# A change to a kernel

A Trainium2 kernel in raw Bass for eight cores. Each change is traced through the code before it is run; then its result is given, and at the end why.

## The inputs

From the reference program:

~~~python
kernel_name = 'mk_hybrid_d1_jaxref_1024_317c5b'
~~~

The reference program's inputs, by name, type and shape, before any split over the cores:

~~~text
L0_attn_a_x: float32 [8, 2048, 1024]
L0_attn_a_q_proj_weight: float32 [1024, 1024]
L0_attn_a_k_proj_weight: float32 [1024, 1024]
L0_attn_a_v_proj_weight: float32 [1024, 1024]
L0_attn_a_o_proj_weight: float32 [1024, 1024]
L0_attn_b_Wq: float32 [1024, 1024]
L0_attn_b_Wv: float32 [1024, 1024]
L0_attn_b_Wg: float32 [1024, 1024]
L0_attn_b_Wo: float32 [1024, 1024]
L0_attn_b_beta: float32 [16]
L0_attn_b_ln_gamma: float32 [1024]
L0_attn_b_ln_beta: float32 [1024]
L0_ffn_gw1: float32 [256, 1024]
L0_ffn_gb1: float32 [256]
L0_ffn_gw2: float32 [8, 256]
L0_ffn_gb2: float32 [8]
L0_ffn_qWm: float32 [1024, 1024]
L0_ffn_qU: float32 [8, 1024, 16]
L0_ffn_qS: float32 [8, 16]
L0_ffn_qV: float32 [8, 16, 1024]
L0_ffn_qb: float32 [1024]
L0_ffn_kWm: float32 [1024, 1024]
L0_ffn_kU: float32 [8, 1024, 16]
L0_ffn_kS: float32 [8, 16]
L0_ffn_kV: float32 [8, 16, 1024]
L0_ffn_kb: float32 [1024]
L0_ffn_vWm: float32 [1024, 1024]
L0_ffn_vU: float32 [8, 1024, 16]
L0_ffn_vS: float32 [8, 16]
L0_ffn_vV: float32 [8, 16, 1024]
L0_ffn_vb: float32 [1024]
L0_ffn_oWm: float32 [1024, 1024]
L0_ffn_oU: float32 [8, 1024, 16]
L0_ffn_oS: float32 [8, 16]
L0_ffn_oV: float32 [8, 16, 1024]
L0_ffn_ob: float32 [1024]
~~~

## The kernel

This version passes the check below. Parts that the changes do not touch are left out, as marked.

~~~python
import numpy as np
import ml_dtypes
import concourse.bass as bass
import concourse.mybir as mybir
from concourse.bass_utils import run_bass_kernel_spmd
F32 = mybir.dt.float32
BF16 = mybir.dt.bfloat16
AF = mybir.ActivationFunctionType
ALU = mybir.AluOpType
AX = mybir.AxisListType
D = 1024
T = 2048
ND = 8
NT = 16
NP = 8
DH = 64
CH = 512
EPS = 1e-5
ASCALE = float(DH) ** -0.5
NRING = 6
FFN = ("f1", "f2")
class Grp:
    def __init__(self, kind, L, args, n, w, by="v"):
        self.kind, self.L, self.args = kind, L, args
        self.n, self.w, self.by = n, w, by
        self.f = self.rel = self.bank = None
        self.before = None
class Cyc:
    def __init__(self, g, tk, last):
        self.g, self.tk, self.last = g, tk, last
        self.tiles = []
        self.pv = self.dn = None
class Att:
    def __init__(self, L, h, p, n):
        self.L, self.h, self.p = L, h, p
        self.n = n
        self.gi = None
class Plan:
    def __init__(self):
        self.steps = []
        self.at = {}
        self.nf = self.nv = self.na = 0
        self.nt = self.ncy = self.nd = self.ng = 0
        self.tick = 0
        self.later = []
        self.banks = [7]
        self.turn = 0
        self.bank_user = {}
        self.cnt = {}
        self.raws = {}
        self.norms = []
    def step(self, *a):
        self.steps.append(a)
    def count(self, name, key=None, n=1):
        self.cnt[name] = self.cnt.get(name, 0) + n
        if key is not None:
            self.at[key] = self.cnt[name]
        return self.cnt[name]
    def delay(self, d, key, *a):
        self.later.append((self.tick + d, key, a))
    def flush(self, upto=None, key=None):
        keep = []
        for due, k, a in self.later:
            if (upto is not None and due <= upto) or (key is not None and k == key):
                self.special(a)
            else:
                keep.append((due, k, a))
        self.later = keep
    def special(self, a):
        if a[0] == "neg":
            self.count("neg", ("neg",) + a[1:])
        elif a[0] == "rs":
            self.count("rs", ("rs",) + a[1:])
        elif a[0] == "ln2":
            self.count("ln2", ("ln2",) + a[1:])
        self.step(*a)
    def advance(self):
        self.tick += 1
        self.flush(upto=self.tick)
    def begin(self, grp):
        bank = self.banks[self.turn % len(self.banks)]
        self.turn += 1
        grp.bank = bank
        grp.before = self.bank_user.get(bank)
        self.bank_user[bank] = grp
        self.nf += 1
        grp.f = self.nf
        self.at[("f", grp.kind, grp.L) + grp.args] = grp.f
    def atoms(self, grp, i0, i1):
        if i0 == 0:
            if grp.kind == "T":
                self.flush(key=("ln", grp.L, grp.args[0]))
            self.begin(grp)
        self.step("F", grp, i0, i1)
        if i1 == grp.n:
            if grp.by == "v":
                self.nv += 1
                grp.rel = self.nv
                self.at[("v", grp.kind, grp.L) + grp.args] = grp.rel
            else:
                self.na += 1
                grp.rel = self.na
                self.at[("a", grp.kind, grp.L) + grp.args] = grp.rel
            self.step("fe", grp)
            self.after(grp)
    def after(self, grp):
        L, k, a = grp.L, grp.kind, grp.args
# ... lines 108 to 111 left out
            self.count("sq", ("sqq", L) + a)
            self.step("sq", L, "Q", a[0], a[1], a[2])
        elif k == "NQ":
            self.delay(1, ("neg", L) + a, "neg", L, a[0], a[1])
        elif k == "O" and a[1] == 1:
            t = a[0]
            self.step("xs", L, t)
# ... lines 119 to 133 left out
        elif k in ("EK", "EQ", "EO") and a[-1] == 1:
            self.raw_next(L, grp.rel)
    def raw_next(self, L, rel):
        if self.raws[L]:
            self.step("rl", L, self.raws[L].pop(0), rel)
    def xl(self, L, t):
        if L in FFN:
            self.count("ob", ("ob", L, t))
        self.step("xl", L, t)
    def norm(self, L, t):
        self.count("ln1", ("ln1", L, t))
        self.step("ln1", L, t)
        self.delay(1, ("ln", L, t), "rs", L, t)
        self.delay(2, ("ln", L, t), "ln2", L, t)
    def dense(self, items):
        for it in items:
            if isinstance(it, Grp):
                self.atoms(it, 0, it.n)
                self.advance()
            else:
                self.do(it)
    def do(self, st):
        self.step(*st)
    def snap(self):
        return (self.nf, self.nv, self.na)
def build_plan():
    P = Plan()
    def o_items(L, tiles, by="v"):
        out = []
        for i, t in enumerate(tiles):
            if t == 0:
                out += [("xl", L, x) for x in range(3)]
            out += [Grp("O", L, (t, 0), ND, 1.0), Grp("O", L, (t, 1), ND, 1.0)]
            if L != "f2" and i > 0:
                out.append(Grp("T", L, (tiles[i - 1],), ND, 0.35, by))
        if L != "f2":
            out.append(Grp("T", L, (tiles[-1],), ND, 0.35, by))
        return out
    def kq_items(L, h, p, k_ch):
        out = []
        if L in FFN:
            if k_ch:
                out += [Grp("EK", L, (p, i), 4, 0.35) for i in range(2)]
            out += [Grp("EQ", L, (h, p, i), 4, 0.35) for i in range(2)]
        elif (h, p) != (1, NP - 1):
            nx = (h, p + 1) if p + 1 < NP else (1, 0)
            out += [("wl", L, "K") + nx, ("wl", L, "Q") + nx]
        ks = [Grp("K", L, (p, ch), ND, 1.0) for ch in k_ch]
        qs = [Grp("Q", L, (h, p, cl), ND, 1.0) for cl in range(2)]
        nk = [Grp("NK", L, (p, ch // 2), 2, 1.0) for ch in k_ch[::2]]
        nq = Grp("NQ", L, (h, p), 2, 1.0)
        for g in nk + [nq]:
            P.at[("nid", g.kind, L) + g.args] = len(P.norms)
            P.norms.append(g)
        if len(ks) == 4:
            out += ks[:3] + [nk[0], ks[3], qs[0], nk[1], qs[1], nq]
        elif len(ks) == 2:
            out += ks + [qs[0], nk[0], qs[1], nq]
        else:
            out += qs + [nq]
        return out
    def do(st):
        if st[0] == "xl":
            P.xl(st[1], st[2])
        elif st[0] == "wl":
            P.count("wl" + st[2], st)
            P.step("wl", st)
        else:
            P.step(*st)
    P.do = do
    def attention(L, h, jobs):
        P.banks, P.turn = [7], 0
# ... lines 206 to 232 left out
        for items, by in jobs:
# ... lines 234 to 236 left out
                 for k in range(len(cyc))]
        done_w = 0.0
        credit = 0.0
        qi, ai = 0, 0
        def fill(k, must):
            nonlocal qi, ai, done_w, credit
            while qi < len(queue):
                it, by, early = queue[qi]
                if not isinstance(it, Grp):
                    P.do(it)
                    qi += 1
                    continue
                if credit <= 0 and not must:
                    return
                if it.kind == "Q" and k < early:
                    return
                a1 = it.n if must else min(it.n, ai + max(1, int(credit / it.w + 0.999)))
                P.atoms(it, ai, a1)
                credit -= (a1 - ai) * it.w
                done_w += (a1 - ai) * it.w
                ai = a1
                if ai == it.n:
                    qi, ai = qi + 1, 0
                    return
        pend = []
        def close(c):
            P.step("PV", c)
            pend.append(c)
            if len(pend) == 2 or c.last:
                P.nd += 1
                for x in pend:
                    x.dn = P.nd
                P.step("D", list(pend))
                pend.clear()
            if c.last:
                P.step("ge", c.g, c)
                P.count("cx", ("cx", L, h, c.g.p))
                P.step("gn", c.g)
        for k, c in enumerate(cyc):
            P.step("S", c)
            P.step("E", c)
# ... lines 278 to 296 left out
                fill(k, True)
            P.advance()
        close(cyc[-1])
        while qi < len(queue):
            fill(len(cyc), True)
    P.banks, P.turn = [7, 0, 1, 2, 3], 0
    do(("wl", "a", "V", 0, 0))
# ... lines 304 to 307 left out
    def do_x(st):
        if st[0] == "norm":
            P.norm("x", st[1])
        else:
            do(st)
    P.do = do_x
    items = [("norm", 0)]
# ... lines 315 to 318 left out
    P.flush(upto=P.tick + 5)
    jobs = []
# ... lines 321 to 330 left out
    P.flush(upto=P.tick + 5)
    jobs = []
# ... lines 333 to 337 left out
    P.flush(upto=P.tick + 5)
    def tail(L):
        P.banks, P.turn = [7, 0, 1, 2, 3], 0
        P.step("att_off", P.nt, P.nv)
        P.dense(o_items(L, list(range(8, NT)), "a"))
        P.flush(upto=P.tick + 5)
    def ffn(L):
        seq = [x for p in range(NP) for x in (("K", 0, p), ("Q", 0, p))] + [("Q", 1, 0)]
        for p in range(1, NP):
            seq.append(("Q", 1, p))
            if p <= 4:
                seq += [("O", 2 * p - 2), ("O", 2 * p - 1)]
        P.raws[L] = seq
        P.step("f_load", L, P.ncy, P.nd)
        P.count("lr", ("lr", L))
        P.count("gl", ("gl", L))
        for key in ("Uv", "Uk", "Uq", ("V", 0), ("V", 1), ("V", 2)):
            P.step("rl", L, key, 0)
        if L == "f1":
            tail("a")
        else:
            b_tail()
        P.count("gate", ("gate", L))
        P.step("gate", L, P.nv, P.na, P.ng)
        for key in (("V", 3), ("V", 4), ("V", 5)):
            P.step("rl", L, key, 0)
        items = []
        for blk in range(ND):
            items += [Grp("EV", L, (blk, j), 1, 1.0) for j in range(2)]
        for m in range(NT):
            items += [Grp("V", L, (m, j), ND, 1.0) for j in range(2)]
        items += kq_items(L, 0, 0, (0, 1, 2, 3))
        P.dense(items)
        P.flush(upto=P.tick + 5)
        jobs = []
        for p in range(1, NP):
            jobs.append((kq_items(L, 0, p, (0, 1, 2, 3)), p))
        jobs.append((kq_items(L, 1, 0, ()), NP))
        attention(L, 0, jobs)
        P.flush(upto=P.tick + 5)
        jobs = []
        P.count("ol", ("ol", L))
        P.step("o_load", L)
        eo = []
        for blk in range(ND):
            eo.append([Grp("EO", L, (blk, j), 1, 1.0) for j in range(2)])
        for p in range(1, NP):
            its = kq_items(L, 1, p, ())
            if p <= 4:
                its += eo[2 * p - 2] + eo[2 * p - 1]
            jobs.append((its, p))
        jobs.append((o_items(L, list(range(8))), NP))
        attention(L, 1, jobs)
        P.flush(upto=P.tick + 5)
# ... lines 392 to 395 left out
        P.banks, P.turn = [7, 0, 1, 2, 3, 4, 5, 6], 0
# ... lines 397 to 420 left out
    def b_tail():
        P.dense(o_items("b", list(range(12, NT)), "a"))
        P.flush(upto=P.tick + 5)
# ... lines 424 to 428 left out
def _mk_consts():
    identb = np.eye(128, dtype=np.float32).astype(ml_dtypes.bfloat16)
    ones = np.ones((128, 128), dtype=ml_dtypes.bfloat16)
    p = np.arange(128)[:, None]
    f = np.arange(128)[None, :]
    tri = (f >= p).astype(np.float32)
    tri2 = np.concatenate([tri, tri], axis=1).astype(ml_dtypes.bfloat16)
    selp = np.zeros((128, 8), dtype=np.float32)
    for q in range(128):
        selp[q, q // 16] = 1.0
    return dict(IDENTB=identb, ONES=ones, TRI=tri2, SELP=selp)
ARENA = {"x": ("XB", None), "a": ("XA", "XB"), "f1": ("XB", "XA"),
         "b": ("XA", "XB"), "f2": ("XB", "XA")}
NEXT = {"x": "a", "a": "f1", "f1": "b", "b": "f2"}
SRC = {"x": "xin", "a": "xin", "f1": "Xs", "b": "Xs", "f2": "Xs"}
DST = {"a": "Xs", "f1": "Xs", "b": "Xs", "f2": "y"}
class Eng:
    def __init__(self, eng):
        self.e = eng
        self.seen = {}
    def wait_ge(self, sem, v):
        if v and v > self.seen.get(sem.name, 0):
            self.seen[sem.name] = v
            self.e.wait_ge(sem, v)
def build_program():
    nc = bass.Bass("TRN2", target_bir_lowering=False)
    P = build_plan()
    at = P.at
    dr = {}
    def din(name, shape, dtype=F32):
        dr[name] = nc.dram_tensor(name, shape, dtype, kind="ExternalInput")
# ... lines 460 to 483 left out
    dr["y"] = nc.dram_tensor("y", [T, D], F32, kind="ExternalOutput")
    dr["Xs"] = nc.dram_tensor("Xs", [T, D], F32, kind="Internal")
    def sb(name, shape, dt):
        return nc.alloc_sbuf_tensor(name, shape, dt)
    XA = sb("XA", [128, 16384], BF16)
    XB = sb("XB", [128, 16384], BF16)
    KT = sb("KT", [128, 16384], BF16)
    VT = sb("VT", [128, 16384], BF16)
    W1 = sb("W1", [128, 8192], BF16)
    ARE = {"XA": XA, "XB": XB}
    IDENTB = sb("IDENTBs", [128, 128], BF16)
    ONES = sb("ONESs", [128, 128], BF16)
    TRI = sb("TRIs", [128, 256], BF16)
    SELP = sb("SELPs", [128, 8], F32)
    CST = sb("CST", [128, 64], F32)
    FBQ, FBK = CST[:, 0:8], CST[:, 8:16]
    GB1, GB2 = CST[:, 16:18], CST[:, 18:26]
    FS = CST[:, 26:30]
    BETA, GAM, BET = CST[:, 30:38], CST[:, 38:46], CST[:, 46:54]
    EPSC = CST[:, 54:55]
    GW2 = sb("GW2s", [128, 16], F32)
    LAM = sb("LAM", [128, 8], F32)
    NGAM = sb("NGAM", [128, 8], F32)
    CAR = sb("CAR", [128, 8], F32)
    SM = sb("SM", [128, 96], F32)
    NEGC = sb("NEGC", [128, 16], F32)
    KMX = sb("KMX", [128, 32], F32)
    PRT = sb("PRT", [128, 128], F32)
    STT = [sb(f"STT{i}", [128, 12], F32) for i in range(2)]
    MV = [sb(f"MV{i}", [128, 2], F32) for i in range(2)]
    RSD = [sb(f"RSD{i}", [128, 2], F32) for i in range(2)]
    MISC = sb("MISC", [128, 29 * 1024], BF16)
    mo = [0]
    def misc(n):
        a = MISC[:, mo[0]:mo[0] + n]
        mo[0] += n
        return a
    RING = [misc(1024) for _ in range(NRING)]
    QT = [misc(1024) for _ in range(2)]
    KS = misc(1024)
    QS = misc(1024)
    RAWB = [misc(2048) for _ in range(2)]
    RAW = [a.bitcast(F32) for a in RAWB]
    LVT = {x: misc(1024) for x in "kqv"}
    LU = {x: misc(1024) for x in "kqv"}
    LVT["o"], LU["o"] = LVT["v"], LU["v"]
    SQ = misc(2048)
    DN = misc(1024).bitcast(F32)
    PVF = [misc(1024).bitcast(F32) for _ in range(2)]
    RB = [misc(1024).bitcast(F32) for _ in range(2)]
    OB = misc(2048).bitcast(F32)
# ... lines 535 to 537 left out
    VB = MISC[:, 4096:6144].bitcast(F32)
    YB = [[MISC[:, i * 4096 + d * 512:i * 4096 + (d + 1) * 512] for d in range(ND)]
          for i in range(2)]
    YQ = [MISC[:, 8192 + d * 512:8192 + (d + 1) * 512] for d in range(ND)]
    ST = [MISC[:, 12288 + i * 1024:12288 + (i + 1) * 1024].bitcast(F32) for i in range(2)]
    BM = [MISC[:, 14336 + i * 1024:14336 + (i + 1) * 1024].bitcast(F32) for i in range(4)]
    Z1 = [MISC[:, 18432 + i * 1024:18432 + (i + 1) * 1024].bitcast(F32) for i in range(2)]
    GT = [[VT[:, 8192 + i * 4096 + d * 512:8192 + i * 4096 + (d + 1) * 512]
           for d in range(ND)] for i in range(2)]
    BW = {"bv": KT[:, 0:8192], "bq": KT[:, 8192:16384], "bg": VT[:, 0:8192]}
    PSD = [nc.alloc_psum_tensor(f"psd{i}", [128, 1024], F32) for i in range(2)]
    PSX = [nc.alloc_psum_tensor(f"psx{i}", [128, 512], F32) for i in range(4)]
    BK = [PSD[0][:, 0:512], PSD[0][:, 512:1024], PSD[1][:, 0:512], PSD[1][:, 512:1024],
          PSX[0][:], PSX[1][:], PSX[2][:], PSX[3][:]]
    PVB = [BK[4], BK[5]]
    DENB = BK[6]
    def xcol(name, dt, t0, n):
        o = (t0 // 1024) * 8192 + dt * 1024 + t0 % 1024
        return ARE[name][:, o:o + n]
    def xt(L, dt, t0, n):
        return xcol(ARENA[L][0], dt, t0, n)
    def ctx(L, dt, t0, n):
        return xcol(ARENA[L][1], dt, t0, n)
    def xo(L, t):
        base = (8192 if L == "x" else 0) + (t % 3) * 2048
        return ARE[ARENA[L][0]][:, base:base + 2048].bitcast(F32)
    def xn(L, t):
        base = (8192 if L == "x" else 0) + 6144 + (t % 2) * 1024
        return ARE[ARENA[L][0]][:, base:base + 1024]
    sem = nc.alloc_semaphore
    sSC, sPV, sDN, sFL = sem("t_score"), sem("t_pv"), sem("t_den"), sem("t_grp")
    aEX, aNG, aRS, aGE, aYQ, aGT, aBS = (sem("s_exp"), sem("s_neg"), sem("s_rstd"), sem("s_grp"),
                                         sem("s_ysq"), sem("s_gate"), sem("s_bst"))
    vFE, vGE, vCX, vLN, vXN, vPR, vGT, vBS, vBA, vSF = (
        sem("v_grp"), sem("v_pvout"), sem("v_ctx"), sem("v_stat"), sem("v_xn"), sem("v_pool"),
# ... lines 573 to 575 left out
    dXS = [sem(f"d_xs{i}") for i in range(3)]
    dRW = [sem(f"d_raw{i}") for i in range(6)]
    dWL = {"V": sem("d_wv"), "O": sem("d_wo"), "K": [sem("d_wk0"), sem("d_wk1")],
           "Q": [sem("d_wq0"), sem("d_wq1")]}
    dCO, dLR, dOL, dGL = sem("d_const"), sem("d_lr"), sem("d_ol"), sem("d_gl")
    dBW = [sem(f"d_bw{d}") for d in range(ND)]
    sGA = sem("t_gate")
    aLM = sem("s_lam")
    aSF = sem("s_self")
    consts = [(IDENTB[:], "IDENTB"), (ONES[:], "ONES"), (TRI[:], "TRI"), (SELP[:], "SELP"),
              (FBQ, "fbq"), (FBK, "fbk"), (GB1, "gb1"), (GB2, "gb2"), (FS, "fS"),
              (BETA, "bbeta"), (GAM, "bgam"), (BET, "bbet"), (GW2[:], "gw2"), (OB, "fbo")]
    dv = {}
    n = {"xl": [0] * 3, "xs": [0] * 3}
    for st in P.steps:
        if st[0] == "xl":
# ... lines 592 to 604 left out
    for st in P.steps:
# ... lines 606 to 616 left out
    def rawplace(L, s_):
        if s_ < 2:
            return RAW[s_]
        o = 8192 + (s_ - 2) * 2048
        return ARE[ARENA[L][1]][:, o:o + 2048].bitcast(F32)
    def raw(key):
        return rawplace(key[0], rawslot[key])
    NGV, NGA = 16, 3
    def gate_v(L, n_):
        return (at[("gate", L)] - 1) * NGV + n_
    with nc.Block("main") as blk:
        @blk.tensor
        def _(t_):
# ... lines 630 to 632 left out
            def operands(g):
# ... lines 634 to 639 left out
                if k in ("V", "K", "Q", "bv", "bq", "bg"):
# ... lines 641 to 643 left out
                    for tt in range(hi + 1):
                        if ("v", "T", prev, tt) in at:
                            t.wait_ge(vFE, at[("v", "T", prev, tt)])
                        else:
                            t.wait_ge(aGE, at[("a", "T", prev, tt)])
                if k == "V":
                    if L == "a":
                        t.wait_ge(dWL["V"], 16)
                    else:
                        t.wait_ge(vFE, at[("v", "EV", L, 7, 1)])
                elif k in ("K", "Q"):
                    if L in FFN:
# ... lines 656 to 673 left out
                elif k == "O":
# ... lines 675 to 678 left out
                    else:
# ... lines 680 to 682 left out
                        else:
                            t.wait_ge(vFE, at[("v", "EO", L, 7, 1)])
                elif k == "T":
                    t.wait_ge(vXN, at[("ln2", L, a[0])])
                elif k == "bs":
                    if a[1] == 0:
                        t.wait_ge(vFE, at[("v", "bq", "b", a[0], 7)])
                    else:
                        t.wait_ge(aYQ, 8 * a[0] + 8)
# ... lines 692 to 734 left out
                    c, w = a
                    src = YB[c % 2][i] if w == 0 else YQ[i]
                    return mm(o, ONES[:], src, start=st, stop=sp)
            t.wait_ge(dCO, 16 * 14)
            for st in P.steps:
                if st[0] == "F":
                    g = st[1]
# ... lines 742 to 804 left out
                elif st[0] == "gate":
                    L = st[1]
# ... lines 807 to 823 left out
        def _(s_):
            s = Eng(s_)
            gates = [0]
            nself = [0]
            s.wait_ge(dCO, 16 * 14)
            for st in P.steps:
                if st[0] == "E":
                    c = st[1]
                    g = c.g
                    s.wait_ge(aNG, at[("neg", g.L, g.h, g.p)])
                    sc = ASCALE if g.L == "a" else 1.0
                    col = (g.gi - 1) % 16
                    for (cl, q0, _, ti) in c.tiles:
# ... lines 837 to 842 left out
                        r = RING[(ti - 1) % NRING].rearrange("p (a n) -> p a n", a=2)[:, :, q0:CH]
                        s_.activation(r, pd, AF.Exp, bias=NEGC[:, col:col + 1],
                                      scale=sc).then_inc(aEX, 1)
                elif st[0] == "neg":
                    _, L, h, p = st
                    sc = ASCALE if L == "a" else 1.0
                    gi = at[("att", L, h, p)]
                    col = (gi - 1) % 16
                    s.wait_ge(vFE, at[("v", "NQ", L, h, p)])
                    s_.activation(NEGC[:, col:col + 1], KMX[:, 16 + col:17 + col], AF.Ln).then_inc(aSF, 1)
                    nself[0] += 1
                    s.wait_ge(aSF, nself[0])
                    s_.activation(NEGC[:, col:col + 1], NEGC[:, col:col + 1], AF.Exp,
                                  scale=0.5).then_inc(aSF, 1)
                    nself[0] += 1
                    s.wait_ge(aSF, nself[0])
                    s_.mul(NEGC[:, col:col + 1], NEGC[:, col:col + 1], -sc).then_inc(aNG, 1)
                elif st[0] == "rs":
                    _, L, tt = st
                    s.wait_ge(vLN, at[("ln1", L, tt)])
                    s_.activation(RSD[tt % 2][:, 0:1], MV[tt % 2][:, 1:2], AF.Ln,
                                  bias=EPSC).then_inc(aSF, 1)
                    nself[0] += 1
                    s.wait_ge(aSF, nself[0])
                    s_.activation(RSD[tt % 2][:, 1:2], RSD[tt % 2][:, 0:1], AF.Exp,
                                  scale=-0.5).then_inc(aRS, 1)
                elif st[0] == "fe" and st[1].by == "a":
                    g = st[1]
                    L, a = g.L, g.args
# ... lines 872 to 899 left out
                elif st[0] == "gate":
                    L = st[1]
# ... lines 902 to 909 left out
        def _(v_):
            v = Eng(v_)
            nself = [0]
            gates = [0]
            car_at = {}
            def chain(ins):
                nself[0] += 1
                ins.then_inc(vSF, 1)
            def join():
                v.wait_ge(vSF, nself[0])
            chain(v_.memset(EPSC, EPS))
            v.wait_ge(dCO, 16 * 14)
            chain(v_.tensor_scalar(NGAM[:], GAM, -1.0, None, ALU.mult))
            for st in P.steps:
                if st[0] == "fe" and st[1].by == "v":
                    g = st[1]
                    L, a, k, o = g.L, g.args, g.kind, BK[g.bank]
                    v.wait_ge(sFL, g.f)
# ... lines 928 to 958 left out
                    elif k == "NQ":
                        h, p = a
                        col = 16 + (at[("att", L, h, p)] - 1) % 16
                        chain(v_.reduce_max(KMX[:, 14:15], o, AX.X))
                        join()
                        v.wait_ge(vFE, g.rel - 1)
                        ins = v_.tensor_mul(KMX[:, col:col + 1], KMX[:, 14:15], KMX[:, p:p + 1])
                    elif k in ("EV", "EO"):
                        b, j = a
                        key = (L, ("V" if k == "EV" else "O", b))
# ... lines 969 to 1015 left out
                elif st[0] == "ge":
# ... lines 1017 to 1021 left out
                    v_.tensor_copy(PVF[1], PVB[1])
                    v_.tensor_copy(DN, DENB).then_inc(vGE, 1)
                elif st[0] == "gn":
                    g = st[1]
                    v.wait_ge(vGE, g.gi)
                    chain(v_.reciprocal(DN, DN))
                    join()
                    for cl in range(2):
                        for q in range(4):
                            q0 = 64 * cl + 32 * (q // 2)
                            ins = v_.tensor_copy(RB[cl][32 * q:32 * q + 32, :], DN[q0:q0 + 32, :])
                    chain(ins)
                    join()
                    if g.L in FFN and g.h == 0 and g.p == 0:
                        for tt in (13, 14, 15):
                            v.wait_ge(dXS[tt % 3], dv[("xs", "a" if g.L == "f1" else "b", tt)])
                    for cl in range(2):
                        ins = v_.tensor_mul(ctx(g.L, g.p, g.h * 1024 + cl * CH, CH), PVF[cl], RB[cl])
                    ins.then_inc(vCX, 1)
                elif st[0] == "ln1":
                    _, L, tt = st
                    if L == "x":
                        v.wait_ge(dXL[tt % 3], dv[("xl", L, tt)])
                    else:
                        v.wait_ge(vFE, at[("v", "O", L, tt, 1)])
# ... lines 1047 to 1050 left out
                    join()
                    v_.bn_aggr(MV[tt % 2][:], STT[tt % 2][:]).then_inc(vLN, 1)
                elif st[0] == "ln2":
                    _, L, tt = st
                    v.wait_ge(vLN, at[("ln1", L, tt)])
                    v.wait_ge(aRS, at[("rs", L, tt)])
                    if ("f", "T", L, tt - 2) in at:
                        v.wait_ge(sFL, at[("f", "T", L, tt - 2)])
                    v_.tensor_scalar(xn(L, tt), xo(L, tt), MV[tt % 2][:, 0:1], RSD[tt % 2][:, 1:2],
                                     ALU.subtract, ALU.mult).then_inc(vXN, 1)
                elif st[0] == "pr":
                    _, L, tt = st
# ... lines 1063 to 1093 left out
                elif st[0] == "gate":
                    L = st[1]
                    base = gates[0] * NGV
                    nv_ = [base]
                    def gi_(ins):
                        nv_[0] += 1
                        ins.then_inc(vGT, 1)
                    def gj():
                        v.wait_ge(vGT, nv_[0])
# ... lines 1103 to 1130 left out
                elif st[0] == "o_load" and st[1] in FFN:
                    L = st[1]
                    key = (L, "Uo")
                    v.wait_ge(dRW[rawslot[key]], rawval[key])
                    v.wait_ge(sFL, at[("f", "EV", L, 7, 1)])
                    v_.tensor_scalar(LU["o"], raw(key), SM[:, 63:64], None, ALU.mult).then_inc(vGT, 1)
        @blk.gpsimd
        def _(g_):
            g = Eng(g_)
            for st in P.steps:
                if st[0] == "wl":
                    _, L, x, h, p = st[1]
                    if x == "V":
                        g_.dma_start(W1[:].rearrange("q (i j) -> q i j", i=ND),
# ... lines 1145 to 1162 left out
                elif st[0] == "sq":
# ... lines 1164 to 1176 left out
                    o = (nid % 2) * 1024 + i * CH
                    g_.tensor_mul(SQ[:, o:o + CH], src, src).then_inc(gSQ, 1)
                elif st[0] == "mk":
                    for (cl, s0, m, ti) in st[1].tiles:
                        if m:
                            g.wait_ge(aEX, ti)
                            r = RING[(ti - 1) % NRING].rearrange("p (a n) -> p a n", a=2)[:, :, s0:s0 + 128]
                            g_.tensor_mul(r, r, TRI[:].rearrange("p (a n) -> p a n", a=2)
                                          ).then_inc(gMK, 1)
                elif st[0] == "xl" and st[1] in FFN:
                    _, L, tt = st
                    g.wait_ge(dXL[tt % 3], dv[("xl", L, tt)])
                    g_.tensor_add(xo(L, tt), xo(L, tt), OB).then_inc(gOB, 1)
                elif st[0] == "f_load":
                    L = st[1]
# ... lines 1192 to 1195 left out
                elif st[0] == "o_load" and st[1] in FFN:
                    L = st[1]
# ... lines 1198 to 1204 left out
                elif st[0] == "b_load":
                    g.wait_ge(sPV, st[1])
                    g.wait_ge(sDN, st[2])
                    for d in range(ND):
                        for x in ("bv", "bq", "bg"):
                            g_.dma_start(BW[x][:, d * 1024:(d + 1) * 1024],
                                         dr["bW" + x[1]][d]).then_inc(dBW[d], 16)
        @blk.sync
        def _(p_):
            p = Eng(p_)
            for dst, name in consts:
                p_.dma_start(dst, dr[name][:]).then_inc(dCO, 16)
            for st in P.steps:
                if st[0] == "xl":
                    _, L, tt = st
                    if L == "x":
                        if tt >= 3:
                            p.wait_ge(vXN, at[("ln2", L, tt - 3)])
                    else:
                        p.wait_ge(sFL, at[("f", "bg", "b", 1, 7)] if L == "b" else at[("base", L)])
                        if tt >= 3:
                            p.wait_ge(dXS[tt % 3], dv[("xs", L, tt - 3)])
                            if L != "f2":
                                p.wait_ge(vXN, at[("ln2", L, tt - 3)])
                        if L != "a":
                            before = {"f1": "a", "b": "f1", "f2": "b"}[L]
                            p.wait_ge(dXS[tt % 3], dv[("xs", before, tt)])
                    p_.dma_start(xo(L, tt), dr[SRC[L]][tt * 128:(tt + 1) * 128, :]
                                 ).then_inc(dXL[tt % 3], 16)
                elif st[0] == "xs":
                    _, L, tt = st
                    p.wait_ge(vFE, at[("v", "O", L, tt, 1)])
                    p_.dma_start(dr[DST[L]][tt * 128:(tt + 1) * 128, :], xo(L, tt)
                                 ).then_inc(dXS[tt % 3], 16)
                elif st[0] == "f_load":
                    L = st[1]
                    p.wait_ge(sPV, st[2])
                    p.wait_ge(sDN, st[3])
                    p.wait_ge(sFL, at[("f", "Q", "a", 1, NP - 1, 1)])
                    if L == "f2":
                        p.wait_ge(vBA, at[("ba", 3, 7)])
                    p_.dma_start(GW1, dr["gw1"][:]).then_inc(dGL, 16)
                    p_.dma_start(VB, dr["fbv"][:]).then_inc(dGL, 16)
                elif st[0] == "rl":
                    _, L, key, rel = st
                    if key in (("V", 3), ("V", 4), ("V", 5)):
                        p.wait_ge(vGT, gate_v(L, 10 + key[1]))
                    p.wait_ge(vFE, rel)
                    if key[0] == "U":
                        src = dr["f" + key][:]
                    elif key[0] == "V":
                        src = dr["fWv"][key[1] * 128:(key[1] + 1) * 128, :]
                    elif key[0] == "O":
                        src = dr["fWo"][key[1] * 128:(key[1] + 1) * 128, :]
                    else:
                        src = dr["fW" + key[0].lower()][key[2]]
                    s_ = rawslot[(L, key)]
                    p_.dma_start(rawplace(L, s_), src).then_inc(dRW[s_], 16)
            for i in range(3):
                p.wait_ge(dXS[i], xs_end[i])
    return nc
def host_inputs(inp):
    c = np.ascontiguousarray
    def a(name):
        return np.asarray(inp[name], dtype=np.float32)
    def slices(w):
        return c(w.reshape(8, 128, 8, 128).transpose(0, 3, 2, 1).reshape(8, 128, 1024))
# ... lines 1272 to 1289 left out
    d["fbv"] = c(np.tile(a("L0_ffn_vb").reshape(1, D), (128, 1)))
    d["fbo"] = c(np.tile(a("L0_ffn_ob").reshape(1, D), (128, 1)))
# ... lines 1292 to 1294 left out
    d["gb2"] = c(np.tile(a("L0_ffn_gb2").reshape(1, 8), (128, 1)))
# ... lines 1296 to 1299 left out
def kernel(**inp):
    shared = host_inputs(inp)
    x = np.asarray(inp["L0_attn_a_x"])
    nc = build_program()
    in_maps = []
    for b in range(8):
        m = dict(shared)
        m["xin"] = np.ascontiguousarray(x[b])
        in_maps.append(m)
    res = run_bass_kernel_spmd(nc, in_maps, core_ids=list(range(8)))
    out = np.stack([np.asarray(r["y"]) for r in res.results], axis=0)
    return np.ascontiguousarray(out.astype(np.float32))
~~~

## The check

Each version is built for the chip and then run in the instruction-level simulator with its race detector on. The run must end, and the outputs must be finite and agree with the reference within bounds. A version can fail by a data race, a semaphore race, a deadlock, NaN or inf, wrong values, a read of memory that it has not written, or a refusal by the build. The simulator fills memory that was never written with NaN and refuses most reads of bytes that still belong to an earlier tile. The race detector takes semaphore waits and drains, with what follows from them, as order. Queue order serves between TensorE's matmuls and transposes, except in the row-tile case below; on another engine it does not order a compute instruction's write after an earlier compute instruction's read, whatever the distance. It also counts as data races, when nothing orders them, two engines on one PSUM bank and 32-partition quadrant, reads included; two matmuls from different row tiles of one tiling mode into one bank and quadrant; and two Pool instructions in which different Q7 cores both read or both write the same 16 partitions, the cores being counted from each operand's start partition. A wait on an engine's compute instruction covers its earlier compute instructions. Most reads of SBUF or PSUM bytes last written under another tensor's name are refused, padding included.

## Change 1, to the kernel above

~~~diff
--- before.py
+++ after.py
@@ -20,9 +20,9 @@
 NRING = 6
 FFN = ("f1", "f2")
 class Grp:
-    def __init__(self, kind, L, args, n, w, by="v"):
+    def __init__(self, kind, L, args, n, w, by="v", gap=0):
         self.kind, self.L, self.args = kind, L, args
-        self.n, self.w, self.by = n, w, by
+        self.n, self.w, self.by, self.gap = n, w, by, gap
         self.f = self.rel = self.bank = None
         self.before = None
 class Cyc:
@@ -67,9 +67,7 @@
                 keep.append((due, k, a))
         self.later = keep
     def special(self, a):
-        if a[0] == "neg":
-            self.count("neg", ("neg",) + a[1:])
-        elif a[0] == "rs":
+        if a[0] == "rs":
             self.count("rs", ("rs",) + a[1:])
         elif a[0] == "ln2":
             self.count("ln2", ("ln2",) + a[1:])
@@ -112,7 +110,8 @@
             self.count("sq", ("sqq", L) + a)
             self.step("sq", L, "Q", a[0], a[1], a[2])
         elif k == "NQ":
-            self.delay(1, ("neg", L) + a, "neg", L, a[0], a[1])
+            self.count("neg", ("neg", L) + a)
+            self.step("neg", L, a[0], a[1], grp)
         elif k == "O" and a[1] == 1:
             t = a[0]
             self.step("xs", L, t)
@@ -169,28 +168,31 @@
         if L != "f2":
             out.append(Grp("T", L, (tiles[-1],), ND, 0.35, by))
         return out
-    def kq_items(L, h, p, k_ch):
+    def kq_items(L, h, p, k_ch, extra=()):
         out = []
+        ek, eq = [], []
         if L in FFN:
-            if k_ch:
-                out += [Grp("EK", L, (p, i), 4, 0.35) for i in range(2)]
-            out += [Grp("EQ", L, (h, p, i), 4, 0.35) for i in range(2)]
+            if k_ch and p + 1 < NP:
+                ek = [Grp("EK", L, (p + 1, i), 4, 0.35) for i in range(2)]
+            nh, np_ = (h, p + 1) if p + 1 < NP else (h + 1, 0)
+            if nh < 2:
+                eq = [Grp("EQ", L, (nh, np_, i), 4, 0.35) for i in range(2)]
         elif (h, p) != (1, NP - 1):
             nx = (h, p + 1) if p + 1 < NP else (1, 0)
             out += [("wl", L, "K") + nx, ("wl", L, "Q") + nx]
         ks = [Grp("K", L, (p, ch), ND, 1.0) for ch in k_ch]
         qs = [Grp("Q", L, (h, p, cl), ND, 1.0) for cl in range(2)]
-        nk = [Grp("NK", L, (p, ch // 2), 2, 1.0) for ch in k_ch[::2]]
-        nq = Grp("NQ", L, (h, p), 2, 1.0)
+        nk = [Grp("NK", L, (p, ch // 2), 2, 1.0, gap=2) for ch in k_ch[::2]]
+        nq = Grp("NQ", L, (h, p), 2, 1.0, gap=2)
         for g in nk + [nq]:
             P.at[("nid", g.kind, L) + g.args] = len(P.norms)
             P.norms.append(g)
         if len(ks) == 4:
-            out += ks[:3] + [nk[0], ks[3], qs[0], nk[1], qs[1], nq]
+            out += ks[:3] + [nk[0], ks[3]] + ek + [qs[0], nk[1], qs[1]] + eq + [nq]
         elif len(ks) == 2:
             out += ks + [qs[0], nk[0], qs[1], nq]
         else:
-            out += qs + [nq]
+            out += qs + eq + list(extra) + [nq]
         return out
     def do(st):
         if st[0] == "xl":
@@ -237,9 +239,9 @@
                  for k in range(len(cyc))]
         done_w = 0.0
         credit = 0.0
-        qi, ai = 0, 0
+        qi, ai, done_k = 0, 0, -9
         def fill(k, must):
-            nonlocal qi, ai, done_w, credit
+            nonlocal qi, ai, done_w, credit, done_k
             while qi < len(queue):
                 it, by, early = queue[qi]
                 if not isinstance(it, Grp):
@@ -250,13 +252,15 @@
                     return
                 if it.kind == "Q" and k < early:
                     return
+                if ai == 0 and k < done_k + it.gap and not must:
+                    return
                 a1 = it.n if must else min(it.n, ai + max(1, int(credit / it.w + 0.999)))
                 P.atoms(it, ai, a1)
                 credit -= (a1 - ai) * it.w
                 done_w += (a1 - ai) * it.w
                 ai = a1
                 if ai == it.n:
-                    qi, ai = qi + 1, 0
+                    qi, ai, done_k = qi + 1, 0, k
                     return
         pend = []
         def close(c):
@@ -269,9 +273,11 @@
                 P.step("D", list(pend))
                 pend.clear()
             if c.last:
+                P.flush(key="gn")
                 P.step("ge", c.g, c)
                 P.count("cx", ("cx", L, h, c.g.p))
-                P.step("gn", c.g)
+                for i in range(10):
+                    P.delay(1 + i * min(c.g.n - 2, 10) // 10, "gn", "gn", c.g, i)
         for k, c in enumerate(cyc):
             P.step("S", c)
             P.step("E", c)
@@ -297,6 +303,7 @@
                 fill(k, True)
             P.advance()
         close(cyc[-1])
+        P.flush(key="gn")
         while qi < len(queue):
             fill(len(cyc), True)
     P.banks, P.turn = [7, 0, 1, 2, 3], 0
@@ -342,9 +349,10 @@
         P.dense(o_items(L, list(range(8, NT)), "a"))
         P.flush(upto=P.tick + 5)
     def ffn(L):
-        seq = [x for p in range(NP) for x in (("K", 0, p), ("Q", 0, p))] + [("Q", 1, 0)]
+        seq = [x for p in range(NP) for x in (("K", 0, p), ("Q", 0, p))] + [("Q", 1, 0), ("Q", 1, 1)]
         for p in range(1, NP):
-            seq.append(("Q", 1, p))
+            if p + 1 < NP:
+                seq.append(("Q", 1, p + 1))
             if p <= 4:
                 seq += [("O", 2 * p - 2), ("O", 2 * p - 1)]
         P.raws[L] = seq
@@ -364,6 +372,8 @@
         items = []
         for blk in range(ND):
             items += [Grp("EV", L, (blk, j), 1, 1.0) for j in range(2)]
+        items += [Grp("EK", L, (0, i), 4, 0.35) for i in range(2)]
+        items += [Grp("EQ", L, (0, 0, i), 4, 0.35) for i in range(2)]
         for m in range(NT):
             items += [Grp("V", L, (m, j), ND, 1.0) for j in range(2)]
         items += kq_items(L, 0, 0, (0, 1, 2, 3))
@@ -382,10 +392,7 @@
         for blk in range(ND):
             eo.append([Grp("EO", L, (blk, j), 1, 1.0) for j in range(2)])
         for p in range(1, NP):
-            its = kq_items(L, 1, p, ())
-            if p <= 4:
-                its += eo[2 * p - 2] + eo[2 * p - 1]
-            jobs.append((its, p))
+            jobs.append((kq_items(L, 1, p, (), eo[2 * p - 2] + eo[2 * p - 1] if p <= 4 else ()), p))
         jobs.append((o_items(L, list(range(8))), NP))
         attention(L, 1, jobs)
         P.flush(upto=P.tick + 5)
@@ -566,7 +573,7 @@
         return ARE[ARENA[L][0]][:, base:base + 1024]
     sem = nc.alloc_semaphore
     sSC, sPV, sDN, sFL = sem("t_score"), sem("t_pv"), sem("t_den"), sem("t_grp")
-    aEX, aNG, aRS, aGE, aYQ, aGT, aBS = (sem("s_exp"), sem("s_neg"), sem("s_rstd"), sem("s_grp"),
+    aEX, aGE, aYQ, aGT, aBS = (sem("s_exp"), sem("s_grp"),
                                          sem("s_ysq"), sem("s_gate"), sem("s_bst"))
     vFE, vGE, vCX, vLN, vXN, vPR, vGT, vBS, vBA, vSF = (
         sem("v_grp"), sem("v_pvout"), sem("v_ctx"), sem("v_stat"), sem("v_xn"), sem("v_pool"),
@@ -578,13 +585,16 @@
     dWL = {"V": sem("d_wv"), "O": sem("d_wo"), "K": [sem("d_wk0"), sem("d_wk1")],
            "Q": [sem("d_wq0"), sem("d_wq1")]}
     dCO, dLR, dOL, dGL = sem("d_const"), sem("d_lr"), sem("d_ol"), sem("d_gl")
+    dID = sem("d_ident")
     dBW = [sem(f"d_bw{d}") for d in range(ND)]
     sGA = sem("t_gate")
+    gNG, gRS, gSF = sem("g_guard"), sem("g_rstd"), sem("g_self")
     aLM = sem("s_lam")
     aSF = sem("s_self")
-    consts = [(IDENTB[:], "IDENTB"), (ONES[:], "ONES"), (TRI[:], "TRI"), (SELP[:], "SELP"),
+    consts = [(ONES[:], "ONES"), (TRI[:], "TRI"), (SELP[:], "SELP"),
               (FBQ, "fbq"), (FBK, "fbk"), (GB1, "gb1"), (GB2, "gb2"), (FS, "fS"),
               (BETA, "bbeta"), (GAM, "bgam"), (BET, "bbet"), (GW2[:], "gw2"), (OB, "fbo")]
+    NCO = 16 * len(consts)
     dv = {}
     n = {"xl": [0] * 3, "xs": [0] * 3}
     for st in P.steps:
@@ -646,6 +656,8 @@
                             t.wait_ge(vFE, at[("v", "T", prev, tt)])
                         else:
                             t.wait_ge(aGE, at[("a", "T", prev, tt)])
+                if k in ("NK", "NQ", "bs"):
+                    t.wait_ge(dCO, NCO)
                 if k == "V":
                     if L == "a":
                         t.wait_ge(dWL["V"], 16)
@@ -683,6 +695,7 @@
                         else:
                             t.wait_ge(vFE, at[("v", "EO", L, 7, 1)])
                 elif k == "T":
+                    t.wait_ge(dID, 16)
                     t.wait_ge(vXN, at[("ln2", L, a[0])])
                 elif k == "bs":
                     if a[1] == 0:
@@ -735,7 +748,6 @@
                     c, w = a
                     src = YB[c % 2][i] if w == 0 else YQ[i]
                     return mm(o, ONES[:], src, start=st, stop=sp)
-            t.wait_ge(dCO, 16 * 14)
             for st in P.steps:
                 if st[0] == "F":
                     g = st[1]
@@ -825,12 +837,15 @@
             s = Eng(s_)
             gates = [0]
             nself = [0]
-            s.wait_ge(dCO, 16 * 14)
+            s_.dma_start(IDENTB[:], dr["IDENTB"][:]).then_inc(dID, 16)
+            for dst, name in consts:
+                s_.dma_start(dst, dr[name][:]).then_inc(dCO, 16)
+            s.wait_ge(dCO, NCO)
             for st in P.steps:
                 if st[0] == "E":
                     c = st[1]
                     g = c.g
-                    s.wait_ge(aNG, at[("neg", g.L, g.h, g.p)])
+                    s.wait_ge(gNG, at[("neg", g.L, g.h, g.p)])
                     sc = ASCALE if g.L == "a" else 1.0
                     col = (g.gi - 1) % 16
                     for (cl, q0, _, ti) in c.tiles:
@@ -843,29 +858,6 @@
                         r = RING[(ti - 1) % NRING].rearrange("p (a n) -> p a n", a=2)[:, :, q0:CH]
                         s_.activation(r, pd, AF.Exp, bias=NEGC[:, col:col + 1],
                                       scale=sc).then_inc(aEX, 1)
-                elif st[0] == "neg":
-                    _, L, h, p = st
-                    sc = ASCALE if L == "a" else 1.0
-                    gi = at[("att", L, h, p)]
-                    col = (gi - 1) % 16
-                    s.wait_ge(vFE, at[("v", "NQ", L, h, p)])
-                    s_.activation(NEGC[:, col:col + 1], KMX[:, 16 + col:17 + col], AF.Ln).then_inc(aSF, 1)
-                    nself[0] += 1
-                    s.wait_ge(aSF, nself[0])
-                    s_.activation(NEGC[:, col:col + 1], NEGC[:, col:col + 1], AF.Exp,
-                                  scale=0.5).then_inc(aSF, 1)
-                    nself[0] += 1
-                    s.wait_ge(aSF, nself[0])
-                    s_.mul(NEGC[:, col:col + 1], NEGC[:, col:col + 1], -sc).then_inc(aNG, 1)
-                elif st[0] == "rs":
-                    _, L, tt = st
-                    s.wait_ge(vLN, at[("ln1", L, tt)])
-                    s_.activation(RSD[tt % 2][:, 0:1], MV[tt % 2][:, 1:2], AF.Ln,
-                                  bias=EPSC).then_inc(aSF, 1)
-                    nself[0] += 1
-                    s.wait_ge(aSF, nself[0])
-                    s_.activation(RSD[tt % 2][:, 1:2], RSD[tt % 2][:, 0:1], AF.Exp,
-                                  scale=-0.5).then_inc(aRS, 1)
                 elif st[0] == "fe" and st[1].by == "a":
                     g = st[1]
                     L, a = g.L, g.args
@@ -912,15 +904,18 @@
             nself = [0]
             gates = [0]
             car_at = {}
+            gn_at = {}
             def chain(ins):
                 nself[0] += 1
                 ins.then_inc(vSF, 1)
             def join():
                 v.wait_ge(vSF, nself[0])
             chain(v_.memset(EPSC, EPS))
-            v.wait_ge(dCO, 16 * 14)
-            chain(v_.tensor_scalar(NGAM[:], GAM, -1.0, None, ALU.mult))
             for st in P.steps:
+                if st[0] == "att_on":
+                    v.wait_ge(dCO, NCO)
+                elif st[0] == "b_begin":
+                    chain(v_.tensor_scalar(NGAM[:], GAM, -1.0, None, ALU.mult))
                 if st[0] == "fe" and st[1].by == "v":
                     g = st[1]
                     L, a, k, o = g.L, g.args, g.kind, BK[g.bank]
@@ -959,10 +954,7 @@
                     elif k == "NQ":
                         h, p = a
                         col = 16 + (at[("att", L, h, p)] - 1) % 16
-                        chain(v_.reduce_max(KMX[:, 14:15], o, AX.X))
-                        join()
-                        v.wait_ge(vFE, g.rel - 1)
-                        ins = v_.tensor_mul(KMX[:, col:col + 1], KMX[:, 14:15], KMX[:, p:p + 1])
+                        ins = v_.reduce_max(KMX[:, col:col + 1], o, AX.X)
                     elif k in ("EV", "EO"):
                         b, j = a
                         key = (L, ("V" if k == "EV" else "O", b))
@@ -1022,22 +1014,29 @@
                     v_.tensor_copy(PVF[1], PVB[1])
                     v_.tensor_copy(DN, DENB).then_inc(vGE, 1)
                 elif st[0] == "gn":
-                    g = st[1]
-                    v.wait_ge(vGE, g.gi)
-                    chain(v_.reciprocal(DN, DN))
-                    join()
-                    for cl in range(2):
-                        for q in range(4):
+                    g, i = st[1], st[2]
+                    if i < 4:
+                        v.wait_ge(vGE, g.gi)
+                        d = DN[:, i * 128:(i + 1) * 128]
+                        chain(v_.reciprocal(d, d))
+                        gn_at[i] = nself[0]
+                    elif i < 8:
+                        v.wait_ge(vSF, gn_at[3])
+                        cl = (i - 4) // 2
+                        for q in range(2 * (i % 2), 2 * (i % 2) + 2):
                             q0 = 64 * cl + 32 * (q // 2)
                             ins = v_.tensor_copy(RB[cl][32 * q:32 * q + 32, :], DN[q0:q0 + 32, :])
-                    chain(ins)
-                    join()
-                    if g.L in FFN and g.h == 0 and g.p == 0:
-                        for tt in (13, 14, 15):
-                            v.wait_ge(dXS[tt % 3], dv[("xs", "a" if g.L == "f1" else "b", tt)])
-                    for cl in range(2):
+                        chain(ins)
+                        gn_at[i] = nself[0]
+                    else:
+                        cl = i - 8
+                        v.wait_ge(vSF, gn_at[5 + 2 * cl])
+                        if g.L in FFN and g.h == 0 and g.p == 0:
+                            for tt in (13, 14, 15):
+                                v.wait_ge(dXS[tt % 3], dv[("xs", "a" if g.L == "f1" else "b", tt)])
                         ins = v_.tensor_mul(ctx(g.L, g.p, g.h * 1024 + cl * CH, CH), PVF[cl], RB[cl])
-                    ins.then_inc(vCX, 1)
+                        if cl == 1:
+                            ins.then_inc(vCX, 1)
                 elif st[0] == "ln1":
                     _, L, tt = st
                     if L == "x":
@@ -1053,10 +1052,10 @@
                 elif st[0] == "ln2":
                     _, L, tt = st
                     v.wait_ge(vLN, at[("ln1", L, tt)])
-                    v.wait_ge(aRS, at[("rs", L, tt)])
+                    v.wait_ge(gRS, at[("rs", L, tt)])
                     if ("f", "T", L, tt - 2) in at:
                         v.wait_ge(sFL, at[("f", "T", L, tt - 2)])
-                    v_.tensor_scalar(xn(L, tt), xo(L, tt), MV[tt % 2][:, 0:1], RSD[tt % 2][:, 1:2],
+                    v_.tensor_scalar(xn(L, tt), xo(L, tt), MV[tt % 2][:, 0:1], RSD[tt % 2][:, 0:1],
                                      ALU.subtract, ALU.mult).then_inc(vXN, 1)
                 elif st[0] == "pr":
                     _, L, tt = st
@@ -1138,6 +1137,21 @@
         def _(g_):
             g = Eng(g_)
             for st in P.steps:
+                if st[0] == "rs":
+                    _, L, tt = st
+                    g.wait_ge(vLN, at[("ln1", L, tt)])
+                    g_.tensor_scalar(RSD[tt % 2][:, 0:1], MV[tt % 2][:, 1:2], EPS, -0.5,
+                                     ALU.add, ALU.pow).then_inc(gRS, 1)
+                elif st[0] == "neg":
+                    _, L, h, q, grp = st
+                    n_ = at[("neg", L, h, q)]
+                    col = (at[("att", L, h, q)] - 1) % 16
+                    g.wait_ge(vFE, grp.rel)
+                    g_.tensor_scalar(NEGC[:, col:col + 1], KMX[:, 16 + col:17 + col], KMX[:, q:q + 1],
+                                     0.5, ALU.mult, ALU.pow).then_inc(gSF, 1)
+                    g.wait_ge(gSF, n_)
+                    g_.tensor_scalar(NEGC[:, col:col + 1], NEGC[:, col:col + 1],
+                                     -ASCALE if L == "a" else -1.0, None, ALU.mult).then_inc(gNG, 1)
                 if st[0] == "wl":
                     _, L, x, h, p = st[1]
                     if x == "V":
@@ -1177,6 +1191,7 @@
                     o = (nid % 2) * 1024 + i * CH
                     g_.tensor_mul(SQ[:, o:o + CH], src, src).then_inc(gSQ, 1)
                 elif st[0] == "mk":
+                    g.wait_ge(dCO, NCO)
                     for (cl, s0, m, ti) in st[1].tiles:
                         if m:
                             g.wait_ge(aEX, ti)
@@ -1185,6 +1200,7 @@
                                           ).then_inc(gMK, 1)
                 elif st[0] == "xl" and st[1] in FFN:
                     _, L, tt = st
+                    g.wait_ge(dCO, NCO)
                     g.wait_ge(dXL[tt % 3], dv[("xl", L, tt)])
                     g_.tensor_add(xo(L, tt), xo(L, tt), OB).then_inc(gOB, 1)
                 elif st[0] == "f_load":
@@ -1212,8 +1228,6 @@
         @blk.sync
         def _(p_):
             p = Eng(p_)
-            for dst, name in consts:
-                p_.dma_start(dst, dr[name][:]).then_inc(dCO, 16)
             for st in P.steps:
                 if st[0] == "xl":
                     _, L, tt = st
~~~

### Trace

**Step 1. The hunks, in order.**
- `Grp` gains `gap`.
- `special` drops "neg". `after` now counts and emits "neg" directly after NQ, with the group attached.
- `kq_items` moves EK/EQ of the next slice behind K and Q, adds `extra`, and gives NK/NQ `gap=2`.
- `fill` tracks `done_k`.
- `close` flushes "gn", then delays ten parts of it. One flush is added after the last close.
- `ffn` changes the raw order `seq`, emits EK(0)/EQ(0,0) before V, and passes EO as `extra`.
- aNG and aRS go. dID, gNG, gRS and gSF appear. `consts` shrinks to 13 and `NCO` is defined.
- Tensor waits move to NK/NQ/bs and T.
- The scalar queue issues the constant loads. Its "neg" and "rs" are removed.
- Vector: dCO is awaited at "att_on", NGAM is written at "b_begin", NQ becomes one reduction, "gn" is split, and "ln2" reads RSD column 0.
- Pool gains "rs" and "neg" and waits for NCO. Sync loses the constant loads.

**Step 2. Constants.** Thirteen transfers add 16 each to dCO, so `NCO` = 208, and every dCO wait asks for the full total. IDENTB has dID with one transfer, awaited at 16. No wait asks for a partial sum of shared transfers. The first T waits dID before it reads IDENTB. ONES is first needed by NK in layer a, after `if k in ("NK", "NQ", "bs"): t.wait_ge(dCO, NCO)`. TRI and OB on Pool stand behind their own NCO waits. The scalar queue waits NCO before its steps.

Does Vector read a constant before "att_on"? Its printed x work is the statistics and `xn`, neither of which reads one. The step that emits "att_on" and the layer-a K/Q evacuations are left out. `memset(EPSC)` writes column 54, and the loads into CST end at column 53, so they do not overlap.

**Step 3. NGAM.** It reads GAM at "b_begin", after the dCO wait of attention a if "att_on" is emitted there. Its reader needs an order on vSF or a later Vector semaphore. Those lines are left out, and this stays a residual risk.

**Step 4. RSD.** Pool waits vLN for tile tt, reads MV column 1, computes (var + EPS)^-0.5 and increments gRS. Vector waits `gRS, at[("rs", L, tt)]` before reading column 0. The count is taken in `special` in the same order as the steps.

Could rs(2) overwrite RSD[0] while ln2(0) reads it? The delays put ln2(0) in front of ln1(2) where a T or several groups lie between, and the vLN wait of ln1(2) covers earlier Vector work. Pool's read of MV is covered too, because ln2(0) waited for it through gRS. The operands are SBUF fp32 columns, so Pool's lack of PSUM access does not matter.

**Step 5. The guard.** NQ writes KMX column 16+col straight from PSUM on Vector. Pool waits `vFE, grp.rel`, which also covers the earlier NK write of `KMX[:, q:q+1]`, so removing the `g.rel - 1` wait leaves no unordered read. The first neg raises gSF to 1 and waits 1; the 16th waits 16; the first in the next layer waits 17. Each has one gSF increment and the wait equals its ordinal. The value is (qmax·kmax)^0.5 times -sc, the same quantity as exp(0.5·ln).

NEGC columns repeat after 16 groups. The next neg waits vFE, behind Vector and TensorE work that waited for the old exponentials. The E step waits gNG with the same key that `count` wrote.

**Step 6. Does the immediate "neg" lock Pool?** Pool waits for NQ's evacuation, and NQ's matmul needs squares that Pool issued earlier in the plan. "mk" for a cycle waits aEX, whose E waits an earlier gNG. Every stream walks `P.steps` in order and these waits name earlier steps, so no cycle forms. `gap` can only return when `must` is false, and the last loop calls `fill(len(cyc), True)`, so the queue drains. The deadline loop inside attention is partly left out.

**Step 7. Split "gn".** For n = 12 the delays are 1 + i: 1, 2, ... 10. For a shorter group of n = 6 they are 1,1,1,2,2,3,3,3,4,4. They never decrease and `flush` keeps list order, so the parts stay in order.
- Parts 0 to 3 take reciprocals of DN[0:128] ... DN[384:512], disjoint slices.
- Part 4 copies q = 0,1 of RB[0], part 5 q = 2,3, and parts 6 and 7 do RB[1]. All wait `gn_at[3]`, which covers all four reciprocals.
- Part 8 waits `gn_at[5]`, part 9 `gn_at[7]`. The chained increment sits on the second copy and covers the first.

Does a copy overwrite RB while the previous group's multiply reads it? Queue order does not serve on Vector. The vSF value of `gn_at[3]` belongs to a reciprocal issued after that multiply, and the wait for it covers the multiply. If `Eng.seen` skips the wait, an equal or higher value was already awaited.

**Step 8. "ge" against the previous "gn".** `P.flush(key="gn")` puts all ten parts in front of the next ge. That ge overwrites PVF and DN. Its opening waits are left out, but the old code had the same need: PVF was last read by the multiply signalling vCX. vCX still fires once per group, on part 9, and covers part 8 and all DN reads. `count("cx")` stays one per group. At attention's end the added flush precedes the remaining fills, so an O group waiting vCX finds its gn earlier.

**Step 9. Raw order.** Consumption: EK0, EQ00, then EK1, EQ01, ..., EK7, EQ07 in kq(0,6), EQ10 in kq(0,7), EQ11 in kq(1,0). In head 1, p=1 gives EQ12, EO0, EO1; p=4 gives EQ15, EO6, EO7; p=5 and 6 give EQ16 and EQ17; p=7 none. `seq` lists K00,Q00,...,K07,Q07,Q10,Q11, then Q12,O0,O1 and so on, with none for p=7. The orders agree, and each reload waits the `rel` of the group just consumed. Slot assignment is left out.

**Step 10. Early EK/EQ.** Is weight slice p overwritten while K(p) still reads it? EK(p+1) follows ks[3], and EQ follows qs[1]. Vector's evacuation waits `sFL, g.f` of that later group, and TensorE matmuls complete in order (the Trainium skill, TensorE page), so the earlier reads are finished. The initial EK/EQ sit after the EV groups and before V. That the evacuated slice lies outside W1, which V reads, is in left-out lines; placing the refill exactly after its last reader fits a single separate slice buffer.

**Step 11. Removed names.** The printed users of aNG and aRS (E, neg, rs, ln2) are all replaced. No printed line still names them. The printed dCO waits use NCO throughout.

**Step 12. Weighing.** No printed line yields a fault. The riskiest new access is the refill of RB by the interleaved parts while an older multiply may read it, closed by `v.wait_ge(vSF, gn_at[3])`. Doubt remains over NGAM's unseen reader, the slice location and "att_on". The forecast is a pass.

Verdict before the run: it passes the check (chance of passing: 80 in 100).

### Result

The version was refused by the build.

~~~text
AssertionError: tensor_scalar on nc.gpsimd: op0=add and op1=pow must each be one of bypass, add, subtract, mult, max, min, is_equal, is_gt, is_ge, is_le, is_lt, the Pool engine's TENSOR_SCALAR op set (neuron-cc: NCC_IXCG966 "Instruction engine check failed (Pool)"; a bit-vector op pair is a Vector-engine-only form there, NCC_IBIR766). not_equal and the bit-vector ops run on nc.vector.tensor_scalar; divide, pow, mod and abs_max on neither engine's tensor_scalar
  line 1317, in kernel: nc = build_program()
  line 1136, in build_program: @blk.gpsimd
  line 1143, in _: g_.tensor_scalar(RSD[tt % 2][:, 0:1], MV[tt % 2][:, 1:2], EPS, -0.5,
~~~

## Trying a fix

The message refuses the first Pool `tensor_scalar` of the "rs" arm, with op0=add and op1=pow: pow is outside Pool's listed set and is excluded on `nc.vector.tensor_scalar` too. Lines 1317, 1136 and 1143 are the build call, the Pool block and that instruction. The change set this off by replacing the scalar queue's Ln and Exp pair with `ALU.pow`. The same slip stands in "neg", whose `ALU.mult, ALU.pow` would be refused next. A repair has to supply both powers from an engine that has them: ScalarE, through Ln and Exp, as the passing kernel did. Pool can keep the product of the two maxima as a `tensor_mul`, so the single NQ reduction stays; ScalarE finishes the guard and signals gNG and gRS.

~~~diff
--- before.py
+++ after.py
@@ -859,4 +859,26 @@
                         s_.activation(r, pd, AF.Exp, bias=NEGC[:, col:col + 1],
                                       scale=sc).then_inc(aEX, 1)
+                elif st[0] == "neg":
+                    _, L, h, p, grp = st
+                    sc = ASCALE if L == "a" else 1.0
+                    col = (at[("att", L, h, p)] - 1) % 16
+                    s.wait_ge(gSF, at[("neg", L, h, p)])
+                    s_.activation(NEGC[:, col:col + 1], NEGC[:, col:col + 1], AF.Ln).then_inc(aSF, 1)
+                    nself[0] += 1
+                    s.wait_ge(aSF, nself[0])
+                    s_.activation(NEGC[:, col:col + 1], NEGC[:, col:col + 1], AF.Exp,
+                                  scale=0.5).then_inc(aSF, 1)
+                    nself[0] += 1
+                    s.wait_ge(aSF, nself[0])
+                    s_.mul(NEGC[:, col:col + 1], NEGC[:, col:col + 1], -sc).then_inc(gNG, 1)
+                elif st[0] == "rs":
+                    _, L, tt = st
+                    s.wait_ge(vLN, at[("ln1", L, tt)])
+                    s_.activation(RSD[tt % 2][:, 0:1], MV[tt % 2][:, 1:2], AF.Ln,
+                                  bias=EPSC).then_inc(aSF, 1)
+                    nself[0] += 1
+                    s.wait_ge(aSF, nself[0])
+                    s_.activation(RSD[tt % 2][:, 0:1], RSD[tt % 2][:, 0:1], AF.Exp,
+                                  scale=-0.5).then_inc(gRS, 1)
                 elif st[0] == "fe" and st[1].by == "a":
                     g = st[1]
@@ -1138,19 +1160,10 @@
             g = Eng(g_)
             for st in P.steps:
-                if st[0] == "rs":
-                    _, L, tt = st
-                    g.wait_ge(vLN, at[("ln1", L, tt)])
-                    g_.tensor_scalar(RSD[tt % 2][:, 0:1], MV[tt % 2][:, 1:2], EPS, -0.5,
-                                     ALU.add, ALU.pow).then_inc(gRS, 1)
-                elif st[0] == "neg":
+                if st[0] == "neg":
                     _, L, h, q, grp = st
-                    n_ = at[("neg", L, h, q)]
                     col = (at[("att", L, h, q)] - 1) % 16
                     g.wait_ge(vFE, grp.rel)
-                    g_.tensor_scalar(NEGC[:, col:col + 1], KMX[:, 16 + col:17 + col], KMX[:, q:q + 1],
-                                     0.5, ALU.mult, ALU.pow).then_inc(gSF, 1)
-                    g.wait_ge(gSF, n_)
-                    g_.tensor_scalar(NEGC[:, col:col + 1], NEGC[:, col:col + 1],
-                                     -ASCALE if L == "a" else -1.0, None, ALU.mult).then_inc(gNG, 1)
+                    g_.tensor_mul(NEGC[:, col:col + 1], KMX[:, 16 + col:17 + col],
+                                  KMX[:, q:q + 1]).then_inc(gSF, 1)
                 if st[0] == "wl":
                     _, L, x, h, p = st[1]
~~~

No pow remains, and the Ln, Exp and `tensor_mul` forms already ran in the passing kernel. Each "neg" raises gSF once and gNG once, each "rs" raises gRS once, so the counts match the existing waits; ScalarE's wait on gSF names an earlier Pool instruction of the same step, so no cycle arises. The vLN wait covers the EPSC memset. The refusal stopped the build before the rest of Pool and Sync, so a hidden fault in the split "gn", NGAM or raw order remains possible. Chance of passing: 77 in 100.

The patched version passed the check.

It was not run on a chip. The patch removes the refused operation: both powers return to ScalarE, so Pool keeps only the guard's product, and "rs" again stands behind the scalar queue's `s.wait_ge(dCO, NCO)`. The try's statement that a repair "has to" take both powers from ScalarE goes too far: the message bars pow from `tensor_scalar`, not from every Pool or Vector instruction.

## Why change 1 failed

The deciding rule is the build's own: an operation is accepted per engine and instruction form, and `pow` fits the `tensor_scalar` of neither Pool nor Vector. Before the change, `AF.Ln` and `AF.Exp` on ScalarE formed both powers, so no `tensor_scalar` there needed `pow`. `ALU.add` and `ALU.mult` beside it were acceptable.

On a chip. The build refuses this version, so no program exists and nothing reaches a chip.

The trace in hindsight. Step 4 went wrong. It described "(var + EPS)^-0.5" on Pool and closed operand legality with "the operands are SBUF fp32 columns", which checks memory and dtype but never whether `ALU.pow` is an operation that Pool's `tensor_scalar` takes. Step 5 repeated the omission for `0.5, ALU.mult, ALU.pow`. The diff showed `pow` newly used on Pool while the lines it removed computed both powers through activations; that called for an operation check. The allowed list itself comes from the message.

Step 5's gSF count, one increment per "neg", is right for the failing version, and it holds in the patched version as well. Step 12's "No printed line yields a fault" is false; it ranked the RB refill as riskiest and left out the new Pool operations.

To carry over. When arithmetic moves to another engine, check each ALU operation against what that engine's instruction form accepts, besides memory, dtype and semaphores. A `pow` placed in a Pool or Vector `tensor_scalar` is refused by this build.
